# A change to a kernel

A Trainium2 kernel in raw Bass. Each change is traced through the code before it is run; then its result is given, and at the end why.

## The inputs

From the reference program:

~~~python
kernel_name = 'mk_xattn_ffn_d4_seqx_r8_1363f0'
~~~

The reference program's inputs, by name, type and shape:

~~~text
x: float32 [16, 128, 256]
ctx_2048: float32 [16, 128, 256]
mask_1xSxS2_ff0: float32 [1, 128, 128]
mask_BxS2_ff1: float32 [16, 128]
L0_xattn_Wq: float32 [256, 2048]
L0_xattn_bq: float32 [2048]
L0_xattn_Wk: float32 [256, 512]
L0_xattn_bk: float32 [512]
L0_xattn_Wv: float32 [256, 512]
L0_xattn_bv: float32 [512]
L0_xattn_Wo: float32 [2048, 256]
L0_xattn_qn_w: float32 [128]
L0_xattn_kn_w: float32 [128]
L0_ffn_w_gate: float32 [256, 1024]
L0_ffn_w_up: float32 [256, 1024]
L0_ffn_w_down: float32 [1024, 256]
L1_xattn_Wq: float32 [256, 256]
L1_xattn_bq: float32 [256]
L1_xattn_Wk: float32 [256, 256]
L1_xattn_bk: float32 [256]
L1_xattn_Wv: float32 [256, 256]
L1_xattn_bv: float32 [256]
L1_xattn_Wqf: float32 [64, 16]
L1_xattn_Wkf: float32 [64, 16]
L1_xattn_Wo: float32 [256, 256]
L1_xattn_bo: float32 [256]
L1_ffn_wg_router: float32 [32, 256]
L1_ffn_w_gate: float32 [32, 256, 176]
L1_ffn_w_up: float32 [32, 256, 176]
L1_ffn_w_down: float32 [32, 176, 256]
L1_ffn_ws_gate: float32 [256, 352]
L1_ffn_ws_up: float32 [256, 352]
L1_ffn_ws_down: float32 [352, 256]
L2_xattn_wq: float32 [256, 256]
L2_xattn_bq: float32 [256]
L2_xattn_wkv: float32 [512, 256]
L2_xattn_bkv: float32 [512]
L2_xattn_wp: float32 [256, 256]
L2_xattn_bp: float32 [256]
L2_ffn_w_gating: float32 [2, 256, 1024]
L2_ffn_w_linear: float32 [1024, 256]
L3_xattn_Wq: float32 [512, 256]
L3_xattn_Wk: float32 [256, 64]
L3_xattn_Wv: float32 [256, 64]
L3_xattn_Wsk: float32 [256, 64]
L3_xattn_Wsv: float32 [256, 64]
L3_xattn_Wo: float32 [256, 256]
L3_ffn_gate_w: float32 [1024, 256]
L3_ffn_gate_b: float32 [1024]
L3_ffn_val_w: float32 [1024, 256]
L3_ffn_val_b: float32 [1024]
L3_ffn_out_w: float32 [256, 1024]
L3_ffn_out_b: float32 [256]
~~~

## The kernel

This version passes the check below. Parts that the changes do not touch are left out, as marked.

~~~python
import concourse.bass as bass
from concourse import mybir
from contextlib import ExitStack
F32 = mybir.dt.float32
BF16 = mybir.dt.bfloat16
FP8 = mybir.dt.float8e4
I32 = mybir.dt.int32
U32 = mybir.dt.uint32
ALU = mybir.AluOpType
ACT = mybir.ActivationFunctionType
AX = mybir.AxisListType
B, S, H = 16, 128, 256
P = 128
T = B * S
HC = H // P
# ... lines 16 to 34 left out
class Signal:
    def __init__(self, ctx, nc, name, per=1, credit=0):
        self.sem = ctx.enter_context(nc.semaphore(name))
# ... lines 38 to 40 left out
    def at(self, t, k=0):
        value = t * self.per + (self.credit + k + 1)
        assert not isinstance(value, int) or value > 0
        return value
def tile_cols(t, width, count=1):
    return bass.ds(t * width, width * count)
def layernorm(nc, mem, name, keep=False, loads=None):
    ctx = Stage(nc)
    with ctx:
        def sb(what, shape, dt=F32):
            return ctx.enter_context(nc.sbuf_tensor(f"{name}_{what}", shape, dt))
        mean, diff, var, rstd, shift = (sb(w, [P, B]) for w in ("mean", "diff", "var", "rstd", "shift"))
        xn = sb("xn", [P, 4, H])
        turned = [ctx.enter_context(nc.psum_tensor(f"{name}_turned{j}", [P, H], F32)) for j in range(4)]
        step = Signal(ctx, nc, f"{name}_step")
# ... lines 56 to 61 left out
        with nc.Block() as block:
# ... lines 63 to 101 left out
            def _(act):
                act.sem_inc(moved.sem, 4)
                with act.Fori(0, B // 4) as t:
                    for j in range(4):
# ... lines 106 to 112 stand in the diff
    ctx = Stage(nc)
    with ctx:
        def sb(what, shape, dt=F32):
            return ctx.enter_context(nc.sbuf_tensor(f"ga_{what}", shape, dt))
        def bank(what):
            return ctx.enter_context(nc.psum_tensor(f"ga_{what}", [P, 512], F32))
        def signal(what, per=1, credit=0):
            return Signal(ctx, nc, f"ga_{what}", 2 * per, credit)
        w = mem.ga
        xt, ct = sb("xt", [P, 2, HC, P]), sb("ct", [P, 2, HC, P])
# ... lines 123 to 136 left out
        proj = [bank(f"proj{j}") for j in range(2)]
# ... lines 138 to 144 stand in the diff
        unit_slot = {0: 3, 1: 4, 3: 5, 4: 6, 5: 7, 7: 8}
        row_turned, row_moved = Signal(ctx, nc, "ga_row_turned"), Signal(ctx, nc, "ga_row_moved")
        row_stat = Signal(ctx, nc, "ga_row_stat")
        staged = signal("staged", 2)
# ... lines 149 to 173 left out
        stat = signal("stat", 1)
        ready = signal("ready")
        LAST = 2 * NKV - 1
        K_FIRST, Q_FIRST, V_FIRST = 1, 2, 3
        def number(n, last=False):
            b, g = divmod(n, NKV)
            return 6 * b + 3 + g if g < NKV - 1 else 6 * (b + 1) + (0 if last else 2)
        def number_in(t, n, last=False):
# ... lines 182 to 192 left out
        with nc.Block() as block:
# ... lines 194 to 198 left out
            def _(pool):
# ... lines 200 to 221 left out
                def slot(t, n, first, last):
                    b, g = divmod(n, NKV)
                    opening = isinstance(t, int) and t == 0
                    if g == 0 and not last:
                        if opening:
                            pool.wait_ge(row_moved.sem, row_moved.at(unit_of[b + 1]))
                        stage(t, b + 1)
                    if not first:
# ... lines 230 to 235 stand in the diff
                        root_q(t, n + 1)
                    if opening and n == LAST:
                        pool.wait_ge(row_moved.sem, row_moved.at(len(units) - 1))
# ... lines 239 to 241 left out
                pool.wait_ge(row_moved.sem, row_moved.at(0))
# ... lines 243 to 374 left out
            def _(dve):
# ... lines 376 to 449 left out
                def slot(t, n, first, last):
# ... lines 451 to 474 left out
# ... lines 475 to 480 stand in the diff
                dve.wait_ge(mem.bk_loaded.sem, 16)
                bias(0, K_FIRST, k_tok[:, :], w.bk[:, :])
# ... lines 483 to 488 left out
                dve.tensor_tensor(weight[:, :], w.qn[:, :], w.kn[:, :], ALU.mult).then_inc(ready.sem, 1)
# ... lines 490 to 500 left out
            def _(act):
# ... lines 502 to 572 left out
                act.wait_ge(ready.sem, 1)
                move_k(0, 0)
                move_rows(2)
# ... lines 576 to 582 stand in the diff
    ctx = Stage(nc)
    with ctx:
        def sb(what, shape, dt=F32):
            return ctx.enter_context(nc.sbuf_tensor(f"sf_{what}", shape, dt))
        def bank(what):
            return ctx.enter_context(nc.psum_tensor(f"sf_{what}", [P, 512], F32))
        def signal(what, per=1, credit=0):
            return Signal(ctx, nc, f"sf_{what}", per, credit)
        w = mem.sf
        xt = sb("xt", [P, HC, P])
# ... lines 593 to 600 left out
        ht = sb("ht", [P, I // P, P])
# ... lines 602 to 609 stand in the diff
        sized = signal("sized", 2)
# ... lines 611 to 613 left out
        turn = signal("turn", 2, 2)
# ... lines 615 to 617 left out
        stat = signal("stat")
# ... lines 619 to 634 stand in the diff
                        for out, weight in ((gate, w.wg), (up, w.wu)):
                            for c in range(HC):
                                last = pe.matmul(out[n][:, :], xt[:, c, :], weight[:, c, n * N2:(n + 1) * N2], start=(c == 0), stop=(c == HC - 1))
                        last.then_inc(gated.sem, 1)
                def turn_down(t):
                    pe.wait_ge(sparse.sem, sparse.at(t))
                    for n in range(2):
# ... lines 642 to 645 left out
                        last.then_inc(turn.sem, 1)
                    pe.wait_ge(added.sem, added.at(t, -1))
                    for n in range(2):
                        pe.wait_ge(moved.sem, moved.at(t, n))
# ... lines 650 to 659 stand in the diff
                act.sem_inc(silued.sem, 2)
                act.sem_inc(moved.sem, 2)
                def silu(t, n):
                    act.wait_ge(gated.sem, gated.at(t, n))
                    act.wait_ge(multiplied.sem, multiplied.at(t, n - 2))
                    act.activation(act_g[:, n * N2:(n + 1) * N2], gate[n][:, :], ACT.Silu).then_inc(silued.sem, 1)
                def sizes(t, n):
                    act.wait_ge(multiplied.sem, multiplied.at(t, n))
                    if n == 0:
                        act.wait_ge(sparse.sem, sparse.at(t, -1))
                    act.activation(size[:, n * N2:(n + 1) * N2], h[:, n * N2:(n + 1) * N2], ACT.Abs).then_inc(sized.sem, 1)
                def move(t):
                    act.wait_ge(downed.sem, downed.at(t, -1))
# ... lines 673 to 688 stand in the diff
                dve.sem_inc(multiplied.sem, 2)
# ... lines 690 to 694 left out
                def multiply(t):
                    dve.wait_ge(sparse.sem, sparse.at(t, -1))
                    for n in range(2):
                        dve.wait_ge(silued.sem, silued.at(t, n))
                        dve.tensor_tensor(h[:, n * N2:(n + 1) * N2], act_g[:, n * N2:(n + 1) * N2], up[n][:, :], ALU.mult).then_inc(multiplied.sem, 1)
                def sparsify(t):
# ... lines 701 to 715 left out
                    dve.wait_ge(turn.sem, turn.at(t, -1))
# ... lines 717 to 722 left out
                def update(t):
                    dve.wait_ge(downed.sem, downed.at(t))
                    row = mem.x_tile(t)
# ... lines 726 to 737 stand in the diff
CAP_TILES = CAP // P
# ... lines 739 to 748 left out
GROUP = 4
GROUPS = B // GROUP
# ... lines 751 to 760 left out
        self.tensor, self.at = tensor, 0
    def take(self, shape, dt=F32):
# ... lines 763 to 767 left out
    def shaped(self, shape, dt=F32):
# ... lines 769 to 776 left out
class Router:
    def __init__(self, nc, ctx, mem, arena):
        def sb(what, shape, dt=F32):
            return arena.shaped(shape, dt)
        def signal(what):
            return Signal(ctx, nc, f"mr_{what}")
        self.mem = mem
        self.mean, self.diff, self.var, self.rstd, self.shift = (sb(x, [P, B]) for x in ("mean", "diff", "var", "rstd", "shift"))
        self.top_of, self.total = sb("top_of", [P, B]), sb("total", [P, B])
        self.prob, self.slot = sb("prob", [P, B, NE]), sb("slot", [P, B, NE])
        self.top, self.index = sb("top", [P, B, 8]), sb("index", [P, B, 8], U32)
        self.lane, self.row = sb("lane", [P, NE]), sb("row", [P, 1])
        self.chosen, self.product = sb("chosen", [P, TOPK, GROUP, NE], BF16), sb("product", [P, TOPK, GROUP, NE])
        self.picks, self.before = sb("picks", [P, B, NE], BF16), sb("before", [P, B + 1, NE], BF16)
# ... lines 791 to 802 left out
        self.ready = signal("ready")
        self.step = signal("step")
        self.var_ready, self.rooted = signal("var_ready"), signal("rooted")
        self.scaled = signal("scaled")
        self.turned, self.moved = signal("turned"), signal("moved")
# ... lines 808 to 810 left out
        self.done = 0
# ... lines 812 to 831 left out
        mean, diff, var = self.mean[:, cols], self.diff[:, cols], self.var[:, cols]
# ... lines 833 to 838 left out
    def root(self, pool, g):
        a, b = g * GROUP, (g + 1) * GROUP
        pool.wait_ge(self.var_ready.sem, self.var_ready.at(g))
        pool.tensor_tensor(self.rstd[:, a:b], self.var[:, a:b], self.mem.half[:, 0:GROUP], ALU.pow).then_inc(self.rooted.sem, 1)
    def shifts(self, dve, g):
        a, b = g * GROUP, (g + 1) * GROUP
        dve.wait_ge(self.rooted.sem, self.rooted.at(g))
        self.then(dve, dve.scalar_tensor_tensor(self.shift[:, a:b], self.mean[:, a:b], -0.5, self.rstd[:, a:b], ALU.mult, ALU.mult))
# ... lines 847 to 860 left out
    def move(self, act, n):
        act.wait_ge(self.turned.sem, self.turned.at(n))
        act.activation(self.mem.xnt[:, :, n * 2 * P:(n + 1) * 2 * P].rearrange("p c (i s) -> p i c s", i=2),
                       self.pairs[:, :].rearrange("p (i c s) -> p i c s", i=2, c=HC), ACT.Copy).then_inc(self.moved.sem, 1)
# ... lines 865 to 916 left out
    def find_slots(self, dve, g):
# ... lines 918 to 928 left out
        top = self.group(self.top, g)[:, :, 0:TOPK]
# ... lines 930 to 946 left out
    def own(self, dve):
# ... lines 948 to 962 left out
        dve.tensor_scalar(self.both[:, 1, :], self.mem.ident[:, :], self.base[:, 0:1], None, ALU.mult).then_inc(self.owned.sem, 1)
# ... lines 964 to 966 left out
    def make_list(self, dve):
# ... lines 968 to 973 left out
        self.did(dve.tensor_scalar(self.place[:, :], self.owner_i[:, :], RING - 1, None, ALU.bitwise_and))
# ... lines 975 to 981 stand in the diff
    D1 = D + 1
    FC = NH * F // P
    G = GROUPS
    ctx = Stage(nc)
    with ctx:
        def sb(what, shape, dt=F32):
            return ctx.enter_context(nc.sbuf_tensor(f"la_{what}", shape, dt))
        def bank(what):
            return ctx.enter_context(nc.psum_tensor(f"la_{what}", [P, 512], F32))
        def signal(what):
            return Signal(ctx, nc, f"la_{what}")
# ... lines 993 to 1002 left out
        mixed_t = sb("mixed_t", [P, HC, P])
        proj = [bank(f"proj{j}") for j in range(2)]
        feat = proj
        value, pair, mix, turned = bank("value"), bank("pair"), bank("mix"), bank("turned")
        router.pairs, router.scores = bank("route"), bank("scores")
        NP = 2 * HC + FC
        ready, staged = signal("ready"), signal("staged")
        projected, moved = signal("projected"), signal("moved")
        featured, masked = signal("featured"), signal("masked")
        valued, v_moved = signal("valued"), signal("v_moved")
        paired, kv_moved = signal("paired"), signal("kv_moved")
        mixed_s, z_step, normed = signal("mixed"), signal("z_step"), signal("normed")
# ... lines 1015 to 1020 stand in the diff
        with nc.Block() as block:
            @block.sync
            def _(sp):
                sp.dma_start(mem.moe.wr[:, :, :], mem.moe.wr_source).then_inc(route_loaded.sem, 16)
# ... lines 1025 to 1030 stand in the diff
                pool.wait_ge(ready.sem, 2)
                for r in range(2):
                    pool.memset(own[r * F:(r + 1) * F, :, r, :], 1.0).then_inc(ready.sem, 1)
                pool.wait_ge(ready.sem, 4)
                router.constants(pool)
                router.root(pool, 0)
                for t in range(EARLY_ROWS):
                    if t % TG == 1 and t // TG < G - 2:
                        router.root(pool, t // TG + 1)
                    router.scatter(pool, t)
                router.root(pool, G - 1)
            @block.tensor
            def _(pe):
                pe.wait_ge(mem.la_loaded.sem, 16 * mem.la_loads)
                pe.wait_ge(ready.sem, 4)
                pe.wait_ge(route_loaded.sem, 16)
                def project(t, n, pairs):
                    behind(pe, moved, t * NP + n - 2)
                    if n < 2:
                        behind(pe, masked, 2 * TG * t - 2 + n)
# ... lines 1051 to 1059 stand in the diff
                    if j == 0:
# ... lines 1061 to 1065 left out
                def pair_up(t, j):
                    i = t * TG + j
                    pe.wait_ge(masked.sem, masked.at(2 * i + 1))
                    pe.wait_ge(v_moved.sem, v_moved.at(i))
# ... lines 1070 to 1080 left out
                def turn_mixed(t, j):
# ... lines 1082 to 1086 left out
                    last.then_inc(turn.sem, 1)
                def sum_up(t, j):
                    pe.wait_ge(t_moved.sem, t_moved.at(t * TG + j))
                    for c in range(HC):
                        last = pe.matmul(turned[:, H:2 * H], mixed_t[:, c, :], w.wo[:, c, :], start=(c == 0), stop=(c == HC - 1))
                    last.then_inc(summed.sem, 1)
# ... lines 1093 to 1098 stand in the diff
                        project(t, HC + m, [(w.wk[:, c, m * P:(m + 1) * P], mem.ctxt[:, c, cols]) for c in range(HC)])
                    for f in range(FC):
# ... lines 1101 to 1103 left out
                        if g >= 0 and f == 3:
                            router.turn(pe, 2 * g)
                        if g >= 0 and f == 5:
                            router.turn(pe, 2 * g + 1)
                    if g >= 0:
                        router.logits(pe, g)
                    for j in range(TG):
                        features_values(t, j)
                        if j >= 2:
                            sum_up(t, j - 2)
# ... lines 1114 to 1119 stand in the diff
# ... lines 1120 to 1122 left out
                    turn_mixed(t, TG - 1)
# ... lines 1124 to 1129 stand in the diff
                        act.wait_ge(projected.sem, projected.at(t * NP + n))
                        if n < 2 * HC:
                            out, bias = ((qt, w.bq), (kt, w.bk))[n // HC]
                            ins = act.activation(out[:, n % HC, :], proj[n % 2][:, :], ACT.Identity, bias=bias[:, n % HC:n % HC + 1])
# ... lines 1134 to 1136 left out
                        if g >= 0 and n == 2 * HC + 3:
                            router.move(act, 2 * g)
                        if g >= 0 and n == 2 * HC + 5:
                            router.move(act, 2 * g + 1)
# ... lines 1141 to 1150 stand in the diff
                dve.wait_ge(ready.sem, 4)
                def features_values(t, j):
                    i = t * TG + j
                    behind(dve, paired, i - 1)
                    dve.wait_ge(valued.sem, valued.at(i))
                    dve.tensor_tensor(v[:, :, 0:D], value[:, 0:H].rearrange("p (h d) -> p h d", h=NH),
                                      w.bv[:, :].rearrange("p (h d) -> p h d", h=NH), ALU.add).then_inc(v_moved.sem, 1)
# ... lines 1158 to 1178 left out
                def update(t, j):
# ... lines 1180 to 1183 left out
                    dve.wait_ge(summed.sem, summed.at(i))
# ... lines 1185 to 1190 stand in the diff
                        dve.wait_ge(counted.sem, counted.at(t * TG - 1))
                        router.variance(dve, g)
                        router.shifts(dve, g)
                        router.scale(dve, g)
# ... lines 1195 to 1216 left out
def moe(nc, mem, A, router, norm):
# ... lines 1218 to 1222 left out
    ctx = Stage(nc)
    with ctx:
        def sb(what, shape, dt=F32):
            return ctx.enter_context(nc.sbuf_tensor(f"moe_{what}", shape, dt))
        def bank(what):
            return ctx.enter_context(nc.psum_tensor(f"moe_{what}", [P, 512], F32))
        def shared(what, per=1, credit=0):
            return Signal(ctx, nc, f"md_{what}", per, credit)
        def signal(what, per=1, credit=0):
            return Signal(ctx, nc, f"me_{what}", per, credit)
# ... lines 1233 to 1259 left out
        xt = sb("xt", [P, 2, HC, P])
        act_e, h_e = sb("act_e", [P, 2, FE]), sb("h_e", [P, 2, EC * P])
        ht_e = sb("ht_e", [P, 2, EC, P])
        gate, up = ([bank(f"{x}{j}") for j in range(2)] for x in ("gate", "up"))
        turned, down, pairs, scores = bank("turned"), bank("down"), bank("pairs"), bank("scores")
        both, turned_x, turned_h, down_e = gate, up, turned, [down, pairs]
        second = places[:, 0:B * H].rearrange("p (t n) -> p t n", t=B)
        router.pairs, router.scores = pairs, scores
# ... lines 1268 to 1270 left out
        ready = shared("ready")
        gated = shared("gated")
        silued = shared("silued")
# ... lines 1274 to 1297 left out
        valued, v_moved = signal("valued"), signal("v_moved")
        read = [signal(f"read{g}") for g in range(GROUPS)]
        stat = signal("stat")
# ... lines 1301 to 1312 left out
        with nc.Block() as block:
# ... lines 1314 to 1511 left out
                def silu(u):
                    rows = P if u % KC < KC - 1 else REST
                    act.wait_ge(gated.sem, gated.at(u))
                    if u >= 2:
                        act.wait_ge(multiplied.sem, multiplied.at(u - 2))
                    act.activation(act_g[0:rows, u % 2, :], gate[u % 2][0:rows, :], ACT.Silu).then_inc(silued.sem, 1)
# ... lines 1518 to 1567 left out
            def _(dve):
                def multiply(u):
                    rows = P if u % KC < KC - 1 else REST
                    dve.wait_ge(silued.sem, silued.at(u))
                    if u >= KC + 1:
                        dve.wait_ge(downed.sem, downed.at((u - KC - 1) // KC * GROUP + GROUP - 1))
                    dve.tensor_tensor(ht[0:rows, u % (KC + 1), :], act_g[0:rows, u % 2, :], up[u % 2][0:rows, :], ALU.mult).then_inc(multiplied.sem, 1)
# ... lines 1575 to 1639 left out
                for t in range(B):
# ... lines 1641 to 1648 left out
                    dve.bn_stats(mem.stats[:, t, :], row).then_inc(stat.sem, 1)
                    if t % GROUP == GROUP - 1:
                        g = t // GROUP
                        dve.wait_ge(stat.sem, stat.at(t))
# ... lines 1653 to 1660 left out
ROUND = 1.5 * 2.0 ** 23
# ... lines 1662 to 1675 stand in the diff
        dve.wait_ge(self.step.sem, self.done)
    def variance(self, dve, a, b):
        stats = self.mem.stats[:, a:b, :]
        m, d, v = self.mean[:, a:b], self.diff[:, a:b], self.var[:, a:b]
# ... lines 1680 to 1685 left out
    def root(self, pool, n, a, b):
        pool.wait_ge(self.var_ready.sem, self.var_ready.at(n))
        pool.tensor_tensor(self.rstd[:, a:b], self.var[:, a:b], self.mem.half[:, 0:b - a], ALU.pow).then_inc(self.rooted.sem, 1)
    def shifts(self, dve, n, a, b):
        dve.wait_ge(self.rooted.sem, self.rooted.at(n))
        dve.scalar_tensor_tensor(self.shift[:, a:b], self.mean[:, a:b], -0.5, self.rstd[:, a:b], ALU.mult, ALU.mult).then_inc(self.shifted.sem, 1)
    def norm(self, act, t, n):
        act.wait_ge(self.shifted.sem, self.shifted.at(n))
        act.activation(self.rows(t // GROUP)[:, t % GROUP, :], self.mem.x[:, t, :], ACT.Identity,
                       bias=self.shift[:, t:t + 1], scale=self.rstd[:, t:t + 1]).then_inc(self.normed.sem, 1)
    def scales(self, dve, g):
        a, b = g * GROUP, (g + 1) * GROUP
        step = self.mem.x_step[:, a:b]
# ... lines 1699 to 1713 left out
        act.activation(row, row, ACT.Identity, bias=bias, scale=self.scale[:, t:t + 1]).then_inc(self.lifted.sem, 1)
# ... lines 1715 to 1723 left out
class QuantizedWeights:
    def __init__(self, nc, ctx, mem, name, pairs, loaded, arena, turned):
        def sb(what, shape, dt=F32):
            return ctx.enter_context(nc.sbuf_tensor(f"{name}_{what}", shape, dt))
        self.pairs, self.ident, self.loaded, self.turned = pairs, mem.ident, loaded, turned
        self.top, self.step_of, self.per = (sb(w, [P, len(pairs), HC]) for w in ("top", "step_of", "per"))
        self.shifted, self.rounded = (arena.take([P, len(pairs) * HC * H]).rearrange("p (i c n) -> p i c n", i=len(pairs), c=HC) for _ in range(2))
        self.step = Signal(ctx, nc, f"{name}_step")
        self.turn = Signal(ctx, nc, f"{name}_turn")
        self.moved = Signal(ctx, nc, f"{name}_moved")
    def vector(self, dve, i):
        step, top, step_of, per = self.step, self.top, self.step_of, self.per
# ... lines 1736 to 1738 left out
        source, _ = self.pairs[i]
# ... lines 1740 to 1760 left out
        _, target = self.pairs[i]
# ... lines 1762 to 1768 left out
    G = GROUPS
    LASTB = B - 1
    ctx = Stage(nc)
    with ctx:
        def sb(what, shape, dt=F32):
            return ctx.enter_context(nc.sbuf_tensor(f"qa_{what}", shape, dt))
        def bank(what):
            return ctx.enter_context(nc.psum_tensor(f"qa_{what}", [P, 512], F32))
        def signal(what):
            return Signal(ctx, nc, f"qa_{what}")
# ... lines 1779 to 1784 left out
        top, bias = sb("top", [P, U, UH]), sb("bias", [P, U, UH])
# ... lines 1786 to 1788 left out
        shifted, rounded = sb("shifted", [P, H]), sb("rounded", [P, H])
        ot = sb("ot", [P, HC, P])
        score = [bank(f"score{k}") for k in range(U)]
        turned = [bank(f"turned{j}") for j in range(2)]
        mix, od = bank("mix"), bank("od")
        query = [mix, od]
        ready = signal("ready")
# ... lines 1796 to 1799 left out
        turn, pt_moved, mixed_s, mt_moved, backed = signal("turn"), signal("pt_moved"), signal("mixed"), signal("mt_moved"), signal("backed")
        chain, turn_o, o_moved, downed = signal("chain"), signal("turn_o"), signal("o_moved"), signal("downed")
        biased, added = signal("biased"), signal("added")
        def behind(engine, sig, n):
            if n >= 0:
                engine.wait_ge(sig.sem, sig.at(n))
# ... lines 1806 to 1953 left out
                def move_mixed(t):
                    act.wait_ge(turn_o.sem, turn_o.at(t))
                    behind(act, downed, t - 1)
                    act.activation(ot[:, :, :].rearrange("p c n -> p (c n)"), od[:, 0:H], ACT.Copy).then_inc(o_moved.sem, 1)
# ... lines 1958 to 2058 left out
        self.small, self.half = (arena.take([P, 2 * self.WIDTH], FP8).rearrange("p (j n) -> p j n", j=2) for _ in range(2))
        self.over = arena.take([P, 2 * self.WIDTH], BF16).rearrange("p (j n) -> p j n", j=2)
        self.halved = Signal(ctx, nc, f"{name}_halved")
        self.step = Signal(ctx, nc, f"{name}_step", per=4)
# ... lines 2063 to 2066 left out
        source, _ = self.pieces[i]
# ... lines 2068 to 2071 left out
        step = self.step
        if i == 0:
            dve.wait_ge(self.loaded.sem, 16 * self.loads)
        source, target = self.pieces[i]
        small, half, over = self.small[:, i % 2, :], self.half[:, i % 2, :], self.over[:, i % 2, :]
# ... lines 2077 to 2090 left out
    TG = 4
    GT = TG * P
    G = B // TG
# ... lines 2094 to 2096 left out
    ctx = Stage(nc)
    with ctx:
        def sb(what, shape, dt=BF16):
            return ctx.enter_context(nc.sbuf_tensor(f"gf_{what}", shape, dt))
        def bank(what, banks=1):
            return ctx.enter_context(nc.psum_tensor(f"gf_{what}", [P, banks, 512], F32))
        def signal(what, per=1):
            return Signal(ctx, nc, f"gf_{what}", per)
# ... lines 2105 to 2109 left out
        square, cube, part, inner, root, tanh, more, gate, lin, prod, under = (
            sb(x, [P, 2, UC, GT]) for x in ("square", "cube", "part", "inner", "root", "tanh", "more", "gate", "lin", "prod", "under"))
        half = sb("half", [P, 2, UC, GT], FP8)
        small, over = sb("small", [P, 2, FC, GT], FP8), sb("over", [P, 2, FC, GT])
# ... lines 2114 to 2132 left out
        stat = signal("stat", TG)
# ... lines 2134 to 2314 left out
    TG = 4
    GT = TG * P
    NP = 4
    ctx = Stage(nc)
    with ctx:
        def sb(what, shape, dt=F32):
            return ctx.enter_context(nc.sbuf_tensor(f"wp_{what}", shape, dt))
        def bank(what):
            return ctx.enter_context(nc.psum_tensor(f"wp_{what}", [P, 512], F32))
        def signal(what, per=1, credit=0):
            return Signal(ctx, nc, f"wp_{what}", per, credit)
# ... lines 2326 to 2329 left out
        value = [bank(f"value{j}") for j in range(2)]
        zeros = sb("zeros", [W_CTX, WV])
        padded = signal("padded")
        staged = signal("staged", 2 * TG)
# ... lines 2334 to 2336 left out
        v_moved = signal("v_moved", TG, 2)
# ... lines 2338 to 2431 left out
    ctx = Stage(nc)
    with ctx:
        def sb(what, shape, dt=F32):
            return ctx.enter_context(nc.sbuf_tensor(f"wa_{what}", shape, dt))
        def bank(what):
            return ctx.enter_context(nc.psum_tensor(f"wa_{what}", [P, 512], F32))
        def signal(what, per=1, credit=0):
            return Signal(ctx, nc, f"wa_{what}", 2 * per, credit)
# ... lines 2440 to 2446 left out
        top = sb("top", [P, LOWS, QUAD])
# ... lines 2448 to 2453 left out
        turned = [bank(f"turned{j}") for j in range(2)]
# ... lines 2455 to 2464 left out
        turn = signal("turn", U, 2)
# ... lines 2466 to 2476 left out
        stat = signal("stat", 1)
# ... lines 2478 to 2620 left out
                def move_mixed(t, j, u):
                    act.wait_ge(mixed_s.sem, mixed_s.at(t, j * (U // 2) + 2 * u + 1))
                    act.wait_ge(backed.sem, backed.at(t, 2 * j + u - 2))
                    act.activation(mt[:, u, :], mix_t[:, :], ACT.Copy).then_inc(mt_moved.sem, 1)
# ... lines 2625 to 2755 left out
        def sb(what, shape, dt=F32):
            return ctx.enter_context(nc.sbuf_tensor(f"{name}_{what}", shape, dt))
# ... lines 2758 to 2760 left out
        self.up, self.down = sb("up", [P, M]), sb("down", [P, M])
# ... lines 2762 to 2764 left out
        self.step = Signal(ctx, nc, f"{name}_step")
        self.summed = Signal(ctx, nc, f"{name}_summed")
# ... lines 2767 to 2774 left out
        for i, (source, _, _) in enumerate(self.matrices):
            dve.tensor_reduce(self.sums[:, i:i + 1], source, AX.X, ALU.add, apply_absolute_value=True).then_inc(self.step.sem, 1)
    def means(self, dve):
        step, M = self.step, len(self.matrices)
        dve.wait_ge(self.summed.sem, 1)
        for i, (source, _, mean) in enumerate(self.matrices):
            dve.tensor_scalar(mean, self.total[:, i:i + 1], 1.0 / (P * source.shape[1]), 1e-5, ALU.mult, ALU.max).then_inc(step.sem, 1)
        dve.wait_ge(step.sem, 2 * M)
        for i, (_, _, mean) in enumerate(self.matrices):
# ... lines 2784 to 2787 left out
        step, M = self.step, len(self.matrices)
        source, target, _ = self.matrices[i]
# ... lines 2790 to 2797 left out
    ctx = Stage(nc)
    with ctx:
        def sb(what, shape, dt=F32):
            return ctx.enter_context(nc.sbuf_tensor(f"tf_{what}", shape, dt))
        def bank(what, dt=F32):
            return ctx.enter_context(nc.psum_tensor(f"tf_{what}", [P, 2048 // (2 if dt == BF16 else 4)], dt))
        def signal(what):
            return Signal(ctx, nc, f"tf_{what}")
        w = mem.tf
        scale_g, scale_v = sb("scale_g", [P, B]), sb("scale_v", [P, B])
        pre, gate, val, prod, shifted = (sb(x, [P, F]) for x in ("pre", "gate", "val", "prod", "shifted"))
# ... lines 2809 to 2814 left out
        turned, down, turned_in = bank("turned", BF16), bank("down"), bank("turned_in", BF16)
# ... lines 2816 to 2824 left out
        gated, valued = signal("gated"), signal("valued")
        pre_made, val_made, silued, multiplied = signal("pre"), signal("val"), signal("silued"), signal("multiplied")
        chain, per_made = signal("chain"), signal("per")
        lifted, rounded_s = signal("lifted"), signal("rounded")
        turn, moved, downed, added = signal("turn"), signal("moved"), signal("downed"), signal("added")
        def behind(engine, sig, n):
            if n >= 0:
                engine.wait_ge(sig.sem, sig.at(n))
# ... lines 2833 to 2883 left out
                def silu(n):
                    behind(act, multiplied, n - 1)
                    for h in range(2):
                        act.wait_ge(pre_made.sem, pre_made.at(2 * n + h))
                        act.activation(gate[:, h * HALF:(h + 1) * HALF], pre[:, h * HALF:(h + 1) * HALF], ACT.Silu).then_inc(silued.sem, 1)
# ... lines 2889 to 2894 left out
                def move(n):
                    act.wait_ge(turn.sem, turn.at(n))
                    behind(act, downed, n - 1)
                    act.activation(ht[:, :, :].rearrange("p c s -> p (c s)"), turned[:, :], ACT.Copy).then_inc(moved.sem, 1)
# ... lines 2899 to 2991 left out
    def x_tile(self, t):
        return self.tile(self.x, t)
# ... lines 2994 to 2996 left out
    def sb(name, shape, dt=F32):
        return scope.enter_context(nc.sbuf_tensor(name, shape, dt))
# ... lines 2999 to 3010 left out
    def sb(name, shape, dt=F32):
        return arena.shaped(shape, dt)
# ... lines 3013 to 3023 left out
        def sb(name, shape, dt=F32):
            return ctx.enter_context(nc.sbuf_tensor(f"wa_{name}", shape, dt))
# ... lines 3026 to 3034 left out
        def sb(name, shape, dt=F32):
            return ctx.enter_context(nc.sbuf_tensor(f"tf_{name}", shape, dt))
# ... lines 3037 to 3040 left out
def load_first(sp, mem, A):
# ... lines 3042 to 3067 left out
def fill_constants(pool, mem, zeros_set):
# ... lines 3069 to 3079 left out
def load_behind(sp, mem, A, zeros_set):
# ... lines 3081 to 3105 left out
def program(nc, A, out):
    ctx = ExitStack()
    mem = Memory()
    with ctx:
        def sb(name, shape, dt=F32, scope=ctx):
            return scope.enter_context(nc.sbuf_tensor(name, shape, dt))
# ... lines 3112 to 3120 left out
        mem.values = mem.early[:, 0:VALUES]
        mem.xn = mem.values[:, 0:B * XW].rearrange("p (t n) -> p t n", t=B)
# ... lines 3123 to 3128 stand in the diff
        mem.bk_loaded = Signal(ctx, nc, "bk_loaded")
# ... lines 3130 to 3137 left out
        mem.mixed = nc.dram_tensor("mixed", (T, H), F32, kind="Internal").ap()
# ... lines 3139 to 3141 left out
        zeros_set = Signal(ctx, nc, "zeros_set")
# ... lines 3143 to 3159 left out
        g.wg, g.wu = sb("sf_wg", [P, HC, 1024], F32, w0), sb("sf_wu", [P, HC, 1024], F32, w0)
# ... lines 3161 to 3177 stand in the diff
        fourth_rows = mem.early[:, VALUES:VALUES + B * H].rearrange("p (g t n) -> p g t n", g=GROUPS, t=GROUP)
        hold = lambda name, shape: sb(name, shape, F32, w1)
        fourth = RowsNorm(nc, route, "ln4", mem, hold, lambda g: fourth_rows[:, g, :, :], lambda g: fourth_rows[:, g, :, :], values=True)
# ... lines 3181 to 3213 left out
def host_layout(inputs):
# ... lines 3215 to 3243 left out
    gate, up = (a.pop(f"L1_ffn_w_{x}").reshape(NE, HC, P, FE) for x in ("gate", "up"))
    down = a.pop("L1_ffn_w_down")
# ... lines 3246 to 3263 left out
~~~

## The check

Each version is built for the chip and then run in the instruction-level simulator with its race detector on. The run must end, and the outputs must be finite and agree with the reference within bounds. A version can fail by a data race, a semaphore race, a deadlock, NaN or inf, wrong values, a read of memory that it has not written, or a refusal by the build. The simulator fills memory that was never written with NaN and refuses most reads of bytes that still belong to an earlier tile.

## Change 1, to the kernel above

~~~diff
--- before.py
+++ after.py
@@ -106,7 +106,7 @@
                         act.wait_ge(turn_done.sem, turn_done.at(t, j))
                         act.activation(mem.xnt[:, :, bass.ds((t * 4 + j) * P, P)],
                                        turned[j][:, :].rearrange("p (c s) -> p c s", c=HC), ACT.Copy).then_inc(moved.sem, 1)
-def gqa_attention(nc, mem, load_first, load_behind, fill):
+def gqa_attention(nc, mem, load_first, load_behind, fill, norm_next):
     NH, NKV, D = 16, 4, 128
     G = NH // NKV
     EPS = 1e-6
@@ -138,7 +138,7 @@
         turned, turned_p, mixed, summed = bank("turned"), bank("turned_p"), bank("mixed"), bank("summed")
         scored = [bank(f"scored{j}") for j in range(2)]
         xn, warm = sb("xn", [P, GROUP, H]), sb("warm", [P, 1])
-        first_norm = RowsNorm(nc, ctx, "ln0", mem, sb, lambda g: xn, None, values=False)
+        first_norm = RowsNorm(nc, ctx, "ln0", mem, sb, lambda g: xn, None, values=None)
         units = [(0,), (1,)] + [(t, t + 1) for t in range(2, B, 2)]
         unit_of = {t: u for u, tiles in enumerate(units) for t in tiles}
         unit_out = [turned_p[:, 0:H], turned_p[:, H:2 * H], mixed[:, :]] + [turned[:, :]] * 6
@@ -230,6 +230,8 @@
                         norm(t, n - 1)
                     if opening and n in (2, 4):
                         root_rows(1 + n // 2)
+                    if isinstance(t, int) and t == B // 2 - 1 and n in (1, 3, 5):
+                        norm_next.root(pool, n // 2, n // 2 * GROUP, (n // 2 + 1) * GROUP)
                     if g == 2 and not last:
                         root_k(t, b + 1)
                     if not (last and g == NKV - 1):
@@ -475,6 +477,12 @@
                     if early and n in (1, 3):
                         sums(2 + n // 2)
                         spread(2 + n // 2)
+                    if isinstance(t, int) and t == B // 2 - 1:
+                        if n in (0, 2, 4):
+                            dve.wait_ge(stat.sem, stat.at(t, -3))
+                            norm_next.variance(dve, n // 2 * GROUP, (n // 2 + 1) * GROUP)
+                        if n in (2, 4, 6):
+                            norm_next.shifts(dve, n // 2 - 1, (n // 2 - 1) * GROUP, n // 2 * GROUP)
                 sums(0)
                 spread(0)
                 shift_rows(0)
@@ -576,7 +584,7 @@
                 norm_rows(3)
                 passes(act, slot)
                 move_out(B // 2 - 1, LAST)
-def sparse_ffn(nc, mem):
+def sparse_ffn(nc, mem, norm, norm_next):
     I = 1024
     N2 = I // 2
     Q = I // 4
@@ -602,8 +610,10 @@
         gate = [bank(f"gate{j}") for j in range(2)]
         up = [bank(f"up{j}") for j in range(2)]
         turned = [bank(f"turned{j}") for j in range(2)]
-        down = bank("down")
-        staged = signal("staged")
+        down, row_t = bank("down"), bank("row_t")
+        xn, ahead = sb("xn", [P, H]), sb("ahead", [P, GROUP, H])
+        row_normed, row_turned, row_moved = signal("row_normed"), signal("row_turned"), signal("row_moved")
+        ahead_normed, ahead_turned, ahead_moved = signal("ahead_normed"), signal("ahead_turned"), signal("ahead_moved")
         gated = signal("gated", 2, 1)
         silued = signal("silued", 2, 2)
         multiplied = signal("multiplied", 2, 2)
@@ -619,16 +629,26 @@
         with nc.Block() as block:
             @block.gpsimd
             def _(pool):
-                with pool.Fori(0, B) as t:
-                    pool.wait_ge(gated.sem, gated.at(t, -1))
-                    pool.tensor_copy(xt[:, :, :], mem.xnt[:, :, bass.ds(t * P, P)]).then_inc(staged.sem, 1)
+                norm.root(pool, GROUPS - 1, B - GROUP, B)
+                norm_next.root(pool, 0, 0, B - GROUP)
             @block.tensor
             def _(pe):
                 for s, n in ((gated, 1), (turn, 2), (downed, 1)):
                     pe.sem_inc(s.sem, n)
                 pe.wait_ge(mem.sf_loaded.sem, 16 * mem.sf_loads)
+                def turn_row(t):
+                    pe.wait_ge(row_normed.sem, row_normed.at(t))
+                    for c in range(HC):
+                        last = pe.transpose(row_t[:, c * P:(c + 1) * P], xn[:, c * P:(c + 1) * P], mem.ident[:, :])
+                    last.then_inc(row_turned.sem, 1)
+                def turn_ahead(k, out):
+                    pe.wait_ge(ahead_normed.sem, ahead_normed.at(2 * k + 1))
+                    for c in range(HC):
+                        for i in range(2):
+                            last = pe.transpose(out[:, (2 * c + i) * P:(2 * c + i + 1) * P], ahead[:, 2 * k + i, c * P:(c + 1) * P], mem.ident[:, :])
+                    last.then_inc(ahead_turned.sem, 1)
                 def gate_up(t):
-                    pe.wait_ge(staged.sem, staged.at(t))
+                    pe.wait_ge(row_moved.sem, row_moved.at(t))
                     for n in range(2):
                         pe.wait_ge(silued.sem, silued.at(t, n - 2))
                         pe.wait_ge(multiplied.sem, multiplied.at(t, n - 2))
@@ -650,10 +670,18 @@
                         for c in range(4 * n, 4 * n + 4):
                             last = pe.matmul(down[:, 0:H], ht[:, c, :], w.wd[:, c, :], start=(c == 0), stop=(c == I // P - 1))
                     last.then_inc(downed.sem, 1)
+                turn_row(0)
                 gate_up(0)
-                with pe.Fori(1, B) as t:
+                turn_row(1)
+                with pe.Fori(1, B - 1) as t:
                     gate_up(t)
+                    turn_row(t + 1)
                     turn_down(t - 1)
+                gate_up(B - 1)
+                turn_down(B - 2)
+                turn_ahead(0, row_t)
+                pe.wait_ge(silued.sem, silued.at(B - 1, 0))
+                turn_ahead(1, gate[0])
                 turn_down(B - 1)
             @block.scalar
             def _(act):
@@ -673,16 +701,49 @@
                     for n in range(2):
                         act.wait_ge(turn.sem, turn.at(t, n))
                         act.activation(ht[:, 4 * n:4 * n + 4, :].rearrange("p c s -> p (c s)"), turned[n][:, :], ACT.Copy).then_inc(moved.sem, 1)
+                def norm_row(t):
+                    if not isinstance(t, int) or t >= 1:
+                        act.wait_ge(row_turned.sem, row_turned.at(t - 1))
+                    act.activation(xn[:, :], mem.x_tile(t), ACT.Identity, bias=norm.shift[:, bass.ds(t, 1)],
+                                   scale=norm.rstd[:, bass.ds(t, 1)]).then_inc(row_normed.sem, 1)
+                def move_row(t):
+                    act.wait_ge(row_turned.sem, row_turned.at(t))
+                    act.activation(xt[:, :, :].rearrange("p c s -> p (c s)"), row_t[:, 0:H], ACT.Copy).then_inc(row_moved.sem, 1)
+                def norm_ahead(t):
+                    act.wait_ge(norm_next.shifted.sem, norm_next.shifted.at(0))
+                    act.activation(ahead[:, t, :], mem.x[:, t, :], ACT.Identity, bias=norm_next.shift[:, t:t + 1],
+                                   scale=norm_next.rstd[:, t:t + 1]).then_inc(ahead_normed.sem, 1)
+                def move_ahead(k, source):
+                    act.wait_ge(ahead_turned.sem, ahead_turned.at(k))
+                    act.activation(mem.xnt[:, :, 2 * k * P:2 * (k + 1) * P], source[:, :].rearrange("p (c s) -> p c s", c=HC),
+                                   ACT.Copy).then_inc(ahead_moved.sem, 1)
+                act.wait_ge(norm.shifted.sem, norm.shifted.at(GROUPS - 2))
+                norm_row(0)
+                move_row(0)
+                norm_row(1)
                 silu(0, 0)
                 sizes(0, 0)
                 silu(0, 1)
                 sizes(0, 1)
-                with act.Fori(1, B) as t:
+                move_row(1)
+                act.wait_ge(norm.shifted.sem, norm.shifted.at(GROUPS - 1))
+                with act.Fori(1, B - 1) as t:
+                    norm_row(t + 1)
                     silu(t, 0)
                     sizes(t, 0)
                     silu(t, 1)
                     move(t - 1)
                     sizes(t, 1)
+                    move_row(t + 1)
+                silu(B - 1, 0)
+                sizes(B - 1, 0)
+                silu(B - 1, 1)
+                move(B - 2)
+                sizes(B - 1, 1)
+                for t in range(GROUP):
+                    norm_ahead(t)
+                move_ahead(0, row_t)
+                move_ahead(1, gate[0])
                 move(B - 1)
             @block.vector
             def _(dve):
@@ -726,12 +787,20 @@
                     dve.tensor_tensor(row, row, down[:, 0:H], ALU.add).then_inc(added.sem, 1)
                     dve.wait_ge(added.sem, added.at(t))
                     dve.bn_stats(mem.stats_tile(t), row).then_inc(stat.sem, 1)
+                norm.variance(dve, B - GROUP, B)
+                norm.shifts(dve, GROUPS - 1, B - GROUP, B)
                 multiply(0)
                 sparsify(0)
-                with dve.Fori(1, B) as t:
+                with dve.Fori(1, B - 1) as t:
                     multiply(t)
                     sparsify(t)
                     update(t - 1)
+                dve.wait_ge(stat.sem, stat.at(B - 3))
+                norm_next.variance(dve, 0, B - GROUP)
+                multiply(B - 1)
+                norm_next.shifts(dve, 0, 0, B - GROUP)
+                sparsify(B - 1)
+                update(B - 2)
                 update(B - 1)
 NE, TOPK, FE, FS = 32, 6, 176, 352
 CAP = 2 * (T * TOPK // NE)
@@ -975,7 +1044,7 @@
         self.then(dve, dve.scalar_tensor_tensor(self.word[:, :], row, 2.0, self.fresh[:, :], ALU.mult, ALU.add))
         self.then(dve, dve.scalar_tensor_tensor(self.word[:, :], self.scores[0:1, 2 * P:3 * P], 2.0 * NE, self.word[:, :], ALU.mult, ALU.add))
         dve.tensor_copy(self.fetch[:, :], self.word[:, :]).then_inc(self.listed.sem, 1)
-def linear_attention(nc, mem, router):
+def linear_attention(nc, mem, router, norm):
     NH, D, F = 16, 16, 64
     TG = GROUP
     GT = TG * P
@@ -1015,6 +1084,8 @@
         turn, t_moved, summed = signal("turn"), signal("t_moved"), signal("summed")
         biased, added, counted = signal("biased"), signal("added"), signal("counted")
         route_loaded = signal("route_loaded")
+        xn = sb("xn", [P, 2, H])
+        row_normed, row_turned, row_moved = signal("row_normed"), signal("row_turned"), signal("row_moved")
         def behind(engine, sig, n):
             if n >= 0:
                 engine.wait_ge(sig.sem, sig.at(n))
@@ -1025,6 +1096,7 @@
                 sp.wait_ge(route_loaded.sem, 16)
             @block.gpsimd
             def _(pool):
+                norm.root(pool, 1, B - GROUP, B)
                 pool.wait_ge(mem.slots_zeroed.sem, 16 * mem.zero_loads)
                 pool.memset(v[:, :, :], 1.0).then_inc(ready.sem, 1)
                 pool.memset(own[:, :, :, :], 0.0).then_inc(ready.sem, 1)
@@ -1051,9 +1123,16 @@
                     for c, (lhs, rhs) in enumerate(pairs):
                         last = pe.matmul(proj[n % 2][:, :], lhs, rhs, start=(c == 0), stop=(c == len(pairs) - 1))
                     last.then_inc(projected.sem, 1)
+                def turn_row(i):
+                    pe.wait_ge(row_normed.sem, row_normed.at(i))
+                    pe.wait_ge(v_moved.sem, v_moved.at(i))
+                    for c in range(HC):
+                        last = pe.transpose(value[:, H + c * P:H + (c + 1) * P], xn[:, i % 2, c * P:(c + 1) * P], mem.ident[:, :])
+                    last.then_inc(row_turned.sem, 1)
                 def features_values(t, j):
                     i = t * TG + j
                     behind(pe, v_moved, i - 1)
+                    behind(pe, row_moved, min(i, B - GROUP) - 1)
                     for c in range(HC):
                         last = pe.matmul(value[:, 0:H], mem.ctxt[:, c, i * P:(i + 1) * P], w.wv[:, c, :], start=(c == 0), stop=(c == HC - 1))
                     last.then_inc(valued.sem, 1)
@@ -1093,6 +1172,8 @@
                 for t in range(G):
                     g = t - 1
                     cols = slice(t * GT, (t + 1) * GT)
+                    if t >= 1:
+                        pe.wait_ge(row_moved.sem, row_moved.at(t * TG - 1))
                     for m in range(HC):
                         project(t, m, [(w.wq[:, c, m * P:(m + 1) * P], mem.xnt[:, c, cols]) for c in range(HC)])
                     for m in range(HC):
@@ -1114,6 +1195,8 @@
                         if j >= 1:
                             mix_up(t, j - 1)
                         pair_up(t, j)
+                        if t < G - 1:
+                            turn_row(t * TG + j)
                         if j >= 1:
                             turn_mixed(t, j - 1)
                         if g >= 0 and j == 2:
@@ -1124,6 +1207,21 @@
                     sum_up(t, TG - 1)
             @block.scalar
             def _(act):
+                def norm_row(i):
+                    t = i + GROUP
+                    act.wait_ge(norm.shifted.sem, norm.shifted.at(t // (B - GROUP)))
+                    behind(act, row_turned, i - 2)
+                    act.activation(xn[:, i % 2, :], mem.x[:, t, :], ACT.Identity, bias=norm.shift[:, t:t + 1],
+                                   scale=norm.rstd[:, t:t + 1]).then_inc(row_normed.sem, 1)
+                def move_row(i):
+                    t = i + GROUP
+                    act.wait_ge(row_turned.sem, row_turned.at(i))
+                    act.activation(mem.xnt[:, :, t * P:(t + 1) * P], value[:, H:2 * H].rearrange("p (c s) -> p c s", c=HC),
+                                   ACT.Copy).then_inc(row_moved.sem, 1)
+                def move_mixed(i):
+                    act.wait_ge(turn.sem, turn.at(i))
+                    behind(act, summed, i - 1)
+                    act.activation(mixed_t[:, :, :].rearrange("p c s -> p (c s)"), turned[:, 0:H], ACT.Copy).then_inc(t_moved.sem, 1)
                 for t in range(G):
                     g = t - 1
                     for n in range(NP):
@@ -1141,10 +1239,15 @@
                     if g >= 0:
                         router.exp(act, g)
                     for j in range(TG):
-                        i = t * TG + j
-                        act.wait_ge(turn.sem, turn.at(i))
-                        behind(act, summed, i - 1)
-                        act.activation(mixed_t[:, :, :].rearrange("p c s -> p (c s)"), turned[:, 0:H], ACT.Copy).then_inc(t_moved.sem, 1)
+                        if t < G - 1:
+                            if j == 0:
+                                norm_row(t * TG)
+                            move_row(t * TG + j)
+                            if j < TG - 1:
+                                norm_row(t * TG + j + 1)
+                        if j >= 1:
+                            move_mixed(t * TG + j - 1)
+                    move_mixed(t * TG + TG - 1)
             @block.vector
             def _(dve):
                 dve.wait_ge(mem.la_loaded.sem, 16 * mem.la_loads)
@@ -1185,6 +1288,8 @@
                     dve.tensor_tensor(row, row, turned[:, H:2 * H], ALU.add).then_inc(added.sem, 1)
                     dve.wait_ge(added.sem, added.at(i))
                     dve.bn_stats(mem.stats[:, i, :], row).then_inc(counted.sem, 1)
+                norm.variance(dve, B - GROUP, B)
+                norm.shifts(dve, 1, B - GROUP, B)
                 for t in range(G):
                     g = t - 1
                     if g >= 0:
@@ -1662,14 +1767,16 @@
 class RowsNorm:
     def __init__(self, nc, ctx, name, mem, sb, rows, out, values):
         self.mem, self.rows, self.out, self.values = mem, rows, out, values
-        self.mean, self.diff, self.var, self.rstd, self.shift, self.top, self.scale = (
-            sb(f"{name}_{x}", [P, B]) for x in ("mean", "diff", "var", "rstd", "shift", "top", "scale"))
-        self.step = Signal(ctx, nc, f"{name}_step")
+        self.mean, self.diff, self.var, self.rstd, self.shift = (
+            sb(f"{name}_{x}", [P, B]) for x in ("mean", "diff", "var", "rstd", "shift"))
+        self.step, self.done = Signal(ctx, nc, f"{name}_step"), 0
         self.var_ready, self.rooted = Signal(ctx, nc, f"{name}_var_ready"), Signal(ctx, nc, f"{name}_rooted")
         self.shifted, self.normed = Signal(ctx, nc, f"{name}_shifted"), Signal(ctx, nc, f"{name}_normed")
+        if values is None:
+            return
+        self.top, self.scale = sb(f"{name}_top", [P, B]), sb(f"{name}_scale", [P, B])
         self.scaled, self.lifted = Signal(ctx, nc, f"{name}_scaled"), Signal(ctx, nc, f"{name}_lifted")
         self.rounded = Signal(ctx, nc, f"{name}_rounded")
-        self.done = 0
     def then(self, dve, ins):
         ins.then_inc(self.step.sem, 1)
         self.done += 1
@@ -3123,6 +3230,9 @@
         mem.ternary_biases = [A[f"L3_ffn_{x}_b"] for x in ("gate", "val", "out")]
         mem.tf_loaded = Signal(ctx, nc, "tf_loaded")
         mem.ternary_sources = [A[f"L3_ffn_{x}_w"] for x in ("gate", "val", "out")]
+        small = [{x: sb(f"ln_{x}{k}", [P, B]) for x in ("mean", "diff", "var", "rstd", "shift")} for k in range(2)]
+        norms = {n: RowsNorm(nc, ctx, f"ln{n}", mem, lambda what, shape: small[n % 2][what.split("_")[1]], None, None, values=None)
+                 for n in (1, 2)}
         mem.x_loaded = [Signal(ctx, nc, f"x_loaded{g}") for g in range(GROUPS)]
         mem.ident_set, mem.half_set = Signal(ctx, nc, "ident_set"), Signal(ctx, nc, "half_set")
         mem.ctx_loaded = Signal(ctx, nc, "ctx_loaded")
@@ -3161,17 +3271,15 @@
         g.wd = sb("sf_wd", [P, 8, H], F32, w0)
         mem.sf_loaded = Signal(ctx, nc, "sf_loaded")
         gqa_attention(nc, mem, lambda sp: load_first(sp, mem, A), lambda sp: load_behind(sp, mem, A, zeros_set),
-                      lambda pool: fill_constants(pool, mem, zeros_set))
-        layernorm(nc, mem, "ln1")
-        sparse_ffn(nc, mem)
-        layernorm(nc, mem, "ln2")
+                      lambda pool: fill_constants(pool, mem, zeros_set), norms[1])
+        sparse_ffn(nc, mem, norms[1], norms[2])
         route = Stage(nc)
         route.__enter__()
         free = Arena(mem.early[:, VALUES:])
         mem.moe = Memory()
         mem.moe.wr, mem.moe.wr_source = free.shaped([P, HC, NE]), A["L1_ffn_wg_router"].rearrange("(c p) n -> p c n", p=P)
         router = Router(nc, route, mem, free)
-        linear_attention(nc, mem, router)
+        linear_attention(nc, mem, router, norms[2])
         w0.close()
         w1 = ExitStack()
         hold_weights(nc, mem, w1)
~~~

### Trace

1. The diff by hunk.
 - gqa signature gains `norm_next`; `first_norm` gets `values=None`.
 - gqa pool slot: `norm_next.root` at n = 1, 3, 5 of t = 7. gqa DVE slot: `variance` at n = 0, 2, 4 and `shifts` at n = 2, 4, 6.
 - sparse_ffn: bank `row_t`, buffers `xn` and `ahead`, six signals. The pool staging copy and `staged` go, and pool now runs two roots.
 - sparse_ffn PE, ACT and DVE: row and ahead transposes, norms and moves. Loops become `Fori(1, B - 1)` with a peeled tail.
 - linear_attention: `xn` (two slots), three signals, `norm.root(pool, 1, ...)` at the head of pool, and `turn_row` through `value[:, H:2H]`. ACT gets `norm_row`, `move_row` and a shifted `move_mixed`; DVE gets `variance` and `shifts` before the t loop.
 - RowsNorm: `top`, `scale` and their signals are made only if `values` is not None.
 - program: two sets of five [P, B] buffers and `norms` 1 and 2; both layernorm calls go.

2. Names. The lambda in `norms` is called inside the constructor, so `n` is current: "ln1_mean" picks `small[1]["mean"]` and ln2 picks `small[0]`. `self.done` is set before the early return. The sets are disjoint, so ln2's variance cannot overwrite ln1's `rstd`. Closed.

3. gqa, t = 7. `stat` has per 2, so `stat.at(7, -3)` is 14 - 3 + 1 = 12, which means tiles 0..11, exactly groups 0 to 2. Pool slot 1 waits for var_ready 1 from DVE slot 0; DVE slot 2 waits for rooted 1 from pool slot 1. Whether the last pass arrives with an integer t lies in left-out `passes`. No fault shows in the printed lines.

4. sparse_ffn banks: gate 2, up 2, turned 2, down 1, row_t 1, total 8 of 8. It fits as printed.

5. sparse_ffn row hand-over. Can `turn_row(t+1)` overwrite `row_t` before ACT reads tile t? `gate_up(t)` just before it has waited `row_moved.at(t)`. Can `move_row(t+1)` overwrite `xt` while `gate_up(t)` reads it? It waits `row_turned.at(t+1)`, incremented by a PE transpose issued after those matmuls, and the Trainium skill's TensorE page says matmuls start and complete in program order. `xn` is guarded by `row_turned.at(t - 1)`.
 First trips: norm 0, turn 0, move 0, gate_up(0), norm 1, turn 1, move 1. Middle t = 7: norm 8 waits row_turned 8, and move_row(8) waits 9. Last t = 14: norm 15, turn 15, move 15. `gate_up(15)` waits row_moved 16, and 16 increments exist. Closed.

6. Shift values in sparse_ffn. Rows 0 and 1 wait shifted 3, reached in gqa. The loop waits shifted 4, from `norm.shifts(dve, 3, ...)` after pool's root on var_ready 4. Pool has nothing ahead of that root, and DVE's printed lines before the variance wait on nothing from pool. No cycle there.

7. sparse_ffn tail. `stat.at(13)` is 14; updates 0..13 ran in the loop, so 14 is reached. DVE then does variance, multiply(15), shifts. Pool's second root waits ln2 var_ready 1. `turn_ahead(1, gate[0])` follows silued 33: 2 credits, 30 for tiles 0..14, 1 for silu(15, 0). That is the last reader of gate[0].
 PE waits for norm_ahead, behind ACT's sizes(15, 1) and move(14). Those need multiply(15) and turn_down(14), both ahead of the ahead-work. ACT's move(15) needs turn_down(15), which PE issues after both turn_aheads, and these wait only on norm_ahead and silu(15, 0). The tail drains. The layout `(2 * c + i) * P` matches "p (c s)" with s = 256.

8. linear_attention start. ln2 had one `variance` call in sparse_ffn, so var_ready enters at 1. This count takes one increment per call, since the increment is in left-out lines. The numbering of `root` (0, 1, 2, 3 for ln1; 0, 1 for ln2) agrees with it.
 Pool's first instruction group is `norm.root(pool, 1, B - GROUP, B)`, whose first line is `pool.wait_ge(self.var_ready.sem, self.var_ready.at(n))`, value 2. Who gives the second? Only `norm.variance(dve, B - GROUP, B)` in this stage's DVE stream.

9. What stands before that variance on DVE? The stream opens with `dve.wait_ge(mem.la_loaded.sem, 16 * mem.la_loads)` and `dve.wait_ge(ready.sem, 4)`; the function definitions follow, then the variance.
 Who increments `ready`? The pool block is printed whole: `memset(v...)`, `memset(own...)`, and the two memsets in `for r in range(2)`, four in all. Every one is issued after `norm.root`. The pool wait stalls its own stream, so `ready` stays at 0.
 Pool therefore waits for DVE's variance, and DVE waits for pool's memsets. Before this change pool started with `slots_zeroed` and then the memsets, so `ready` reached 4 without DVE. PE also stops on `pe.wait_ge(ready.sem, 4)`.

10. Can anything break the cycle? SP does only the `wr` load. ACT's first projected wait depends on PE, which is stopped. A var_ready left at 2 would need a second increment from the single sparse_ffn call; the same convention would then give ln1 loose waits, and nothing printed suggests it. The cycle stands on every schedule.

11. Remaining places. `turn_row(i)` waits `v_moved.at(i)`, so PE does not write the `value` bank while DVE reads it. `features_values` waits row_moved before rewriting the bank. `xnt` for group t waits `row_moved.at(4t - 1)`: 4, 8, 12, from 12 rows moved. `move_mixed(i - 1)` follows `move_row(i)`, and PE issues turn_row(i) before turn_mixed(i - 1). These agree.

12. Weighing. The sparse_ffn part closes by its counts. The linear_attention stage starts with pool waiting on var_ready 2 and DVE waiting on ready 4, each held by the other. On pool, DVE, PE and ACT no data access of this stage comes before it to fail. The forecast is a deadlock at the start of linear attention.

Verdict before the run: it deadlocks (chance of passing: 4 in 100).

### Result

The version deadlocked.

~~~text
DeadlockException: Deadlock detected!
simulate(): machine quiescent with 40 timeline(s) still parked — deadlock:
  core 0 I-3439: parked on SemWait { wait: SyncWait { sync_type: semaphore, id: 107, ant_name: Some("ln2_var_ready"), wait_mode: sem_ge_imm, wait_value: Some(2), wait_reg: None }, receive_overhead_ns: 35 }
  core 0 I-3650: parked on SemWait { wait: SyncWait { sync_type: semaphore, id: 216, ant_name: Some("la_ready"), wait_mode: sem_ge_imm, wait_value: Some(4), wait_reg: None }, receive_overhead_ns: 12 }
  core 0 I-4501: parked on SemWait { wait: SyncWait { sync_type: semaphore, id: 218, ant_name: Some("la_projected"), wait_mode: sem_ge_imm, wait_value: Some(1), wait_reg: None }, receive_overhead_ns: 8 }
[cut]
~~~

## Trying a fix

Step 9 of the trace found this fault. Its wait for var_ready 2 is I-3439, on "ln2_var_ready"; its wait for ready 4 matches I-3650, on "la_ready". I-4501, on "la_projected" at 1, is downstream. The list of 40 timelines is cut after these three.

~~~diff
--- before.py
+++ after.py
@@ -1097,5 +1097,4 @@
             @block.gpsimd
             def _(pool):
-                norm.root(pool, 1, B - GROUP, B)
                 pool.wait_ge(mem.slots_zeroed.sem, 16 * mem.zero_loads)
                 pool.memset(v[:, :, :], 1.0).then_inc(ready.sem, 1)
@@ -1105,4 +1104,5 @@
                     pool.memset(own[r * F:(r + 1) * F, :, r, :], 1.0).then_inc(ready.sem, 1)
                 pool.wait_ge(ready.sem, 4)
+                norm.root(pool, 1, B - GROUP, B)
                 router.constants(pool)
                 router.root(pool, 0)
~~~

All four memsets now come before the root, so ready reaches 4 without DVE. DVE then raises var_ready to 2, pool raises rooted to 2, and the shifts follow. The root still precedes router.root(pool, 0), which needs DVE's later loop. No count or buffer changes. The remaining risk is a fault in the linear attention rows that the deadlock hid; the printed guards on value, xn and xnt agree, but some neighbouring lines are left out. Chance of passing: 86 in 100.

The patched version passed the check.

The pass confirms that pool and DVE no longer wait for each other, and no hidden fault showed; the patched version was not run on a chip. The message does not name the engine of I-3650: PE and DVE both wait for ready 4, so the parked wait may be PE's, with DVE's in the part that is cut. The patch cures the fault and keeps every part of the change. It gives up only the root's chance to run before the memsets. By the code, DVE's variance could instead move above `dve.wait_ge(ready.sem, 4)`, with the shifts left after it; no run tested that.

## Why change 1 failed

The rule comes from the semaphore waits and in-order streams of the kernel's code: an engine may not wait first for an increment whose producer stands behind a wait on what that engine issues later. Before the change, `linear_attention` had no norm root at the head of pool, so the memsets depended on nothing from DVE in this stage.

A chip would hang too: the debugging page of the Trainium skill names an unsatisfiable set of semaphore waits as a cause of hangs (not run).

The trace in hindsight. The forecast was right. Steps 8 and 9 decided it, and both hold. Recounted: `stat.at(7, -3)` is 12, `silued.at(15, 0)` is 33, `stat.at(13)` is 14, eight banks, `row_moved` 16. Step 8 inferred one increment per variance call from left-out lines; the parked wait and the pass of the patched version fit that count. Step 3 left the integer t to unseen `passes`. The first run got as far as linear attention, so the waits of the gqa and `sparse_ffn` changes drain. The patched version passed, so no second fault was hidden behind the deadlock, and the agreement that step 11 found in the linear attention rows held in the simulator.

To carry over. When a norm is moved into another stage's block, write down for each engine the waits that precede the new call, and check that the producer of each awaited increment is not queued behind a wait on what the waiting engine issues later, directly or through another engine.
